# A change to a kernel

A Trainium2 kernel in raw Bass. Each change is traced through the code before it is run; then its result is given, and at the end why.

## The inputs

From the reference program:

~~~python
kernel_name = 'mk_xattn_ffn_d4_seqx_r8_1e4b64'
~~~

The reference program's inputs, by name, type and shape:

~~~text
x: float32 [4, 256, 256]
ctx_1024: float32 [4, 256, 128]
L0_xattn_Wq: float32 [256, 2048]
L0_xattn_Wk: float32 [128, 2048]
L0_xattn_Wv: float32 [128, 2048]
L0_xattn_Wo: float32 [2048, 256]
L0_xattn_gq: float32 [128]
L0_xattn_gk: float32 [128]
L0_ffn_w_gate: float32 [1024, 256]
L0_ffn_w_up: float32 [1024, 256]
L0_ffn_w_down: float32 [256, 1024]
L1_xattn_Wq: float32 [128, 128]
L1_xattn_bq: float32 [128]
L1_xattn_Wk: float32 [128, 128]
L1_xattn_bk: float32 [128]
L1_ffn_w_gate: float32 [1024, 256]
L1_ffn_w_up: float32 [1024, 256]
L1_ffn_w_down: float32 [256, 1024]
L2_xattn_Wq: float32 [256, 256]
L2_xattn_bq: float32 [256]
L2_xattn_Wk: float32 [128, 256]
L2_xattn_bk: float32 [256]
L2_xattn_Wv: float32 [128, 256]
L2_xattn_bv: float32 [256]
L2_xattn_Wkv_dca: float32 [128, 512]
L2_xattn_bkv_dca: float32 [512]
L2_xattn_qn_w: float32 [16]
L2_xattn_qn_b: float32 [16]
L2_xattn_kn_w: float32 [16]
L2_xattn_kn_b: float32 [16]
L2_xattn_kn_dca_w: float32 [16]
L2_xattn_kn_dca_b: float32 [16]
L2_xattn_Wo: float32 [256, 256]
L2_xattn_bo: float32 [256]
L2_ffn_lut: float32 [16]
L2_ffn_gate_idx: int32 [688, 256]
L2_ffn_up_idx: int32 [688, 256]
L2_ffn_down_idx: int32 [256, 688]
L3_xattn_in_proj_w: float32 [256, 128]
L3_xattn_conv_w: float32 [256, 1, 4]
L3_xattn_conv_b: float32 [256]
L3_xattn_x_proj_w: float32 [40, 256]
L3_xattn_dt_proj_w: float32 [256, 8]
L3_xattn_dt_proj_b: float32 [256]
L3_xattn_A_log: float32 [256, 16]
L3_xattn_D: float32 [256]
L3_ffn_SU_ug: float32 [256]
L3_ffn_SU_dp: float32 [1024]
L3_ffn_Wscale_ug: float32 [2048]
L3_ffn_Wscale_dp: float32 [256]
L3_ffn_W_up: float32 [1024, 256]
L3_ffn_W_gate: float32 [1024, 256]
L3_ffn_W_down: float32 [256, 1024]
~~~

## The kernel

This version passes the check below. Parts that the changes do not touch are left out, as marked.

~~~python
from contextlib import ExitStack
import concourse.bass as bass
from concourse import mybir
F32 = mybir.dt.float32
BF16 = mybir.dt.bfloat16
FP8 = mybir.dt.float8e4
I32 = mybir.dt.int32
U32 = mybir.dt.uint32
ALU = mybir.AluOpType
ACT = mybir.ActivationFunctionType
AX = mybir.AxisListType
P = 128
B, S, DIM, CDIM = 4, 256, 256, 128
T = B * S
NT = T // P
TPH = NT // 2
HALF = T // 2
KD = DIM // P
H0, D0 = 16, 128
FF = 1024
FC = FF // P
# ... lines 22 to 26 left out
STK = 6 * HD2
HPB = 4
VW = 2 * (HD2 + 1)
NST, DTR, TAPS = 16, 8, 4
LN_EPS, RMS_EPS, QK_EPS = 1e-5, 1e-5, 1e-6
EXPO = 0x7F800000
TINY = 2.0 ** -100
BLK = 32
def first_one(n):
    return isinstance(n, int) and n == 0
def build(nc, a, out, stop=99):
    with ExitStack() as ctx:
        def sb(name, shape, dt=F32):
            return ctx.enter_context(nc.sbuf_tensor(name, shape, dt))
        def sem(name):
            return ctx.enter_context(nc.semaphore(name))
        PS = ctx.enter_context(nc.psum_tensor("PS", [P, 8, 512], F32))
        def bank(i):
            return PS[:, i, :]
        PRJ = PS[:, 0:2, :].rearrange("p a n -> p (a n)")
        S_BANK, PT_BANK, O_BANK, W_BANK, SSM_BANK = 2, 4, 5, 6, 7
        X = sb("X", [P, NT, DIM])
# ... lines 49 to 56 left out
        identb = sb("identb", [P, P], BF16)
        ones = sb("ones", [P, 1])
        ctxT = sb("ctxT", [P, T])
        regA = sb("regA", [P, 14336])
        regB = sb("regB", [P, 14336])
# ... lines 62 to 81 left out
        tA = carve(regA)
# ... lines 83 to 89 left out
        ksq = tA(NT, P)
# ... lines 91 to 96 stand in the diff
        rq = [sb(f"rq{i}", [P, NT]) for i in range(2)]
# ... lines 98 to 105 left out
        u3 = tB(2, B, S)
        dt3 = tB(2, B, S)
        du3 = tB(2, B, S)
        dA = tB(2, B, S)
        dBu = tB(2, B, S)
        hs = tB(2, B, S)
        prod = tB(2, B, S)
        y3 = sb("y3", [P, 2, B, S])
        tC = carve(regC)
# ... lines 115 to 121 stand in the diff
        xpT = sb("xpT", [P, 2, DTR + 3 * 2 * NST])
        dtwT = sb("dtwT", [DTR, DIM])
        dtb = sb("dtb", [P, 2])
        A3 = sb("A3", [P, 2, NST])
        D3 = sb("D3", [P, 2])
        dtl = sb("dtl", [DTR, T])
        bc3 = sb("bc3", [96, T], BF16)
# ... lines 129 to 139 stand in the diff
        x8 = tA(TPH, DIM, dt=FP8)
# ... lines 141 to 147 left out
        tA = carve(regA)
# ... lines 149 to 158 left out
        tA = carve(regA)
# ... lines 160 to 190 left out
        LP = (2 * NG + ND) // LUT_PIECES
# ... lines 192 to 196 left out
        tA = carve(regA)
# ... lines 198 to 205 left out
        ld_x, ld_ctx, ld_c, ld_s = sem("ld_x"), sem("ld_ctx"), sem("ld_c"), sem("ld_s")
        w0_ld, wo_ld = [sem("w0_ld0"), sem("w0_ld1")], [sem("wo_ld0"), sem("wo_ld1")]
        const_set, identb_set, sel_set = sem("const_set"), sem("identb_set"), sem("sel_set")
        dvc, plc, acc_ = sem("dve_chain"), sem("pool_chain"), sem("act_chain")
# ... lines 210 to 213 left out
        ksq_done, kss_done, rk_done, kn_done = sem("ksq_done"), sem("kss_done"), sem("rk_done"), sem("kn_done")
        qsq_done, qss_done, rq_done = sem("qsq_done"), sem("qss_done"), sem("rq_done")
        s_mm, nb_done, exp_done, pn_done = sem("s_mm"), sem("nb_done"), sem("exp_done"), sem("pn_done")
        t_mm, pt_evac, o_mm, o_evac, w_mm, w_add = (
# ... lines 218 to 230 stand in the diff
        qk1_mm, qk1_out, e1_mm, nb1_done, exp1, pn1, at_tr, at_out, x1_mm, x1_add = (
            sem(n) for n in ("qk1_mm", "qk1_out", "e1_mm", "nb1_done", "exp1", "pn1", "at_tr", "at_out", "x1_mm", "x1_add"))
        guf_mm, siluf, gated, df_mm, df_add = (sem(n) for n in ("guf_mm", "siluf", "gated", "df_mm", "df_add"))
        kv2_mm, kv2_out, ctr2, sq2, var2, dev2 = (sem(n) for n in ("kv2_mm", "kv2_out", "ctr2", "sq2", "var2", "dev2"))
# ... lines 235 to 255 left out
        STEPS2 = B * H2
# ... lines 257 to 275 stand in the diff
                at = KD * P
                sp.dma_start(w0[par][:, at:at + P], a["Wk0"][:, bass.ds(h * P, P)]).then_inc(w0_ld[par], 16)
# ... lines 278 to 285 stand in the diff
                for par in range(2):
                    sp.wait_ge(q_mm, hp * 2 + (par - 1))
# ... lines 288 to 297 stand in the diff
            sp.dma_start(mask[:, :], a["mask"]).then_inc(ld_2, 16)
            sp.dma_start(lut[:, :], a["lut"].to_broadcast([P, LUT])).then_inc(ld_i2, 16)
# ... lines 300 to 305 stand in the diff
                sp.dma_start(tile, a[name]).then_inc(ld_2, 16)
            for tile, name, n in ((bkv2[:, 0:DIM], "bk2", DIM), (bkv2[:, DIM:], "bv2", DIM), (bdca2, "bdca2", 2 * DIM),
                                  (bq2, "bq2", DIM), (bo2, "bo2", DIM)):
                sp.dma_start(tile, a[name].to_broadcast([P, n])).then_inc(ld_2, 16)
# ... lines 310 to 331 left out
        def _(pool):
            chain = [0]
            def link(ins, base=0):
                chain[0] += 1
                ins.then_inc(plc, 1)
                pool.wait_ge(plc, base + chain[0])
# ... lines 338 to 353 stand in the diff
                                   kraw[:, 4 * j:4 * j + 4, :], ALU.mult).then_inc(ksq_done, 1)
            def key_scale(h, j):
                pool.wait_ge(kss_done, h * 2 + (j + 1))
                pool.tensor_tensor(rk[:, 4 * j:4 * j + 4], kss[:, 4 * j:4 * j + 4], neghalf[:, 0:4],
                                   ALU.pow).then_inc(rk_done, 1)
# ... lines 359 to 361 left out
            def query_scale(h, par):
# ... lines 363 to 405 stand in the diff
                    pool.wait_ge(ld_2, 16 * 13)
                    pool.wait_ge(kv2_out, 12)
                    pool.tensor_tensor(shiftw, shift0[:, 0:H2].unsqueeze(2).to_broadcast([STK, H2, S]),
                                       shift0[:, H2:].unsqueeze(1).to_broadcast([STK, H2, S]), ALU.mult).then_inc(shift_set, 1)
# ... lines 410 to 412 left out
            for st in range(3):
                step = 1 << st
                src = bf[st % 2].rearrange("p (g two s) n -> p g two s n", two=2, s=step)
                dst = bf[(st + 1) % 2].rearrange("p (g two s) n -> p g two s n", two=2, s=step)
# ... lines 417 to 425 left out
        def _(act):
            def ln_out(n):
                act.wait_ge(ln_T, TRANSPOSED.index(n) + 1)
# ... lines 429 to 459 stand in the diff
                         bank(1).rearrange("p (t d) -> p t d", t=4)).then_inc(v_evac, 1)
            def query_out(h, par):
                act.wait_ge(q_mm, h + 1)
                act.copy(qT[par][:, :], PRJ).then_inc(q_evac, 1)
            def key_out(h, par):
# ... lines 465 to 472 stand in the diff
            def exp_scores(g, par, b):
                act.wait_ge(nb_done, g + 1)
                i = b % 2
                for q in range(2):
                    act.activation(p0[i][:, q, :], bank(S_BANK + i)[:, q * S:(q + 1) * S], ACT.Exp,
                                   bias=nb0[:, i, q:q + 1], scale=rq[par][:, 2 * b + q:2 * b + q + 1],
                                   accum_out=ls0[:, i, q:q + 1]).then_inc(exp_done, 1)
            def probs_out(g, i):
                act.wait_ge(t_mm, g + 1)
                act.copy(pT0[i][:, :, :], bank(PT_BANK).rearrange("p (k q) -> p k q", k=2)).then_inc(pt_evac, 1)
# ... lines 483 to 489 stand in the diff
            key_out(0, 0)
            def pair(hp, first, last):
                for par in range(2):
                    h = hp * 2 + par
                    more = not (last and par == 1)
                    for b in range(B):
                        s = 4 * par + b
                        g = hp * 8 + s
                        if not (first and s < 1):
                            probs_out(hp * 8 + (s - 1), (b + 1) % 2)
# ... lines 500 to 507 stand in the diff
                            elif b == 2:
                                query_out(h + 1, 1 - par)
                            else:
                                key_out(h + 1, 1 - par)
# ... lines 512 to 653 left out
        def _(dve):
            chain = [0]
            base = [0]
            def link(ins):
                chain[0] += 1
                ins.then_inc(dvc, 1)
                dve.wait_ge(dvc, base[0] + chain[0])
# ... lines 661 to 680 left out
# ... lines 681 to 687 stand in the diff
                    ins = dve.scalar_tensor_tensor(prod[:, c, :, :], xpad[:, c, :, j:j + S], convw[:, c, j:j + 1],
                                                   prod[:, c, :, :], ALU.mult, ALU.add)
# ... lines 690 to 719 stand in the diff
# ... lines 720 to 752 left out
            def state_in(n, i):
                dve.wait_ge(ssm_mm, n * 4 + (i + 1))
                v = lambda x: x.rearrange("p c b l -> p c (b l)")[:, :, i * HALF:(i + 1) * HALF]
                dve.tensor_tensor(v(dBu), v(du3), bank(SSM_BANK).unsqueeze(1).to_broadcast([P, 2, HALF]),
# ... lines 757 to 779 stand in the diff
                    more = not (last and par == 1)
                    for b in range(B):
# ... lines 782 to 794 stand in the diff
                            elif b == 2:
                                keys_norm(h + 1, 0)
                                keys_ss(h + 1, 1)
                                keys_norm(h + 1, 1)
                        probs_norm(g, b % 2)
                        if not (first and s < 3):
                            add_out(hp * 8 + (s - 3), (b + 1) % B)
                        if more:
                            if b < 2:
                                keys_raw(h + 1, b)
# ... lines 805 to 811 stand in the diff
                pair(hp, False, False)
                assert chain[0] - start == LINKS, (chain[0] - start, LINKS)
            base[0] = LINKS * (H0 // 2 - 3)
# ... lines 815 to 840 stand in the diff
                link(dve.tensor_reduce(amax, blocks(src), AX.X, ALU.max, apply_absolute_value=True))
# ... lines 842 to 847 left out
            def ffn0_gated(tt):
# ... lines 849 to 857 left out
                quantize(h0[tt % 2], mx_am[:, 0:n], mx_s[:, 0:n], mx_i[:, 0:n], h0[tt % 2], h8, hq[tt % 2], hq_done)
# ... lines 859 to 865 stand in the diff
# ... lines 866 to 1077 left out
            for b in range(B + 1):
                for h in range(H2 if b < B else WO2 + 1):
# ... lines 1080 to 1092 left out
                    if h == WO2 and b:
# ... lines 1094 to 1096 left out
                        dve.tensor_tensor(xt, xt, bank(0).rearrange("p (t n) -> p t n", t=2), ALU.add).then_inc(wo2_add, 1)
# ... lines 1098 to 1103 stand in the diff
                dve.wait_ge(sx_done, hf + 1)
# ... lines 1105 to 1128 left out
            ffn(2)
# ... lines 1130 to 1137 stand in the diff
                              start=True, stop=True).then_inc(in_mm, 1)
            def ln_transpose(n):
# ... lines 1140 to 1144 left out
                        last = pe.transpose(bank(k)[:, t * P:(t + 1) * P], xn[:, t, k * P:(k + 1) * P], ident[:, :])
# ... lines 1146 to 1164 stand in the diff
                if j == 0:
# ... lines 1166 to 1176 left out
            def project_q(h, par):
                pe.wait_ge(v_evac, h * 2 + 2)
                pe.wait_ge(kraw_done, h * 2 + 2)
                for i in range(2):
                    for c in range(KD):
                        last = pe.matmul(bank(i), w0[par][:, c * P:(c + 1) * P], xnT[:, c, i * HALF:(i + 1) * HALF],
                                         start=c == 0, stop=c == KD - 1)
                last.then_inc(q_mm, 1)
# ... lines 1185 to 1225 left out
            def output(g, par, b):
# ... lines 1227 to 1231 left out
                for q in range(2):
                    last = pe.matmul(bank(W_BANK)[:, q * DIM:(q + 1) * DIM], oT0[b % 2][:, q * P:(q + 1) * P],
# ... lines 1234 to 1247 stand in the diff
            project_q(0, 0)
            transpose_k(0)
            query_norms(0)
            def pair(hp, first, last):
                for par in range(2):
                    h = hp * 2 + par
                    more = not (last and par == 1)
                    for b in range(B):
                        s = 4 * par + b
                        g = hp * 8 + s
# ... lines 1258 to 1267 stand in the diff
                            output(hp * 8 + (s - 3), par if b >= 3 else 1 - par, (b + 1) % B)
                        if more:
                            if b < 2:
                                project_kv(h + 1, 1 - par, b)
                            elif b == 2:
                                project_q(h + 1, 1 - par)
# ... lines 1274 to 1281 stand in the diff
            pair(H0 // 2 - 1, False, True)
# ... lines 1283 to 1285 left out
            output(G - 3, 1, 1)
# ... lines 1287 to 1308 stand in the diff
# ... lines 1309 to 1316 left out
            def ffn0_down(tt):
# ... lines 1318 to 1326 left out
                for c in range(FC):
                    last = pe.matmul(bank(6 + tt % 2)[:, 0:DIM], hqT[tt % 2][:, c, :], wdT0[:, c, :], start=c == 0, stop=c == FC - 1)
# ... lines 1329 to 1335 stand in the diff
                    for t in range(TPH):
# ... lines 1337 to 1614 left out
    sel = np.tile(np.eye(2 * NST, dtype=np.float32), (3, 1))
# ... lines 1616 to 1621 left out
    part, head, extra = np.meshgrid(np.arange(3), np.arange(H2), np.arange(2), indexing="ij")
# ... lines 1623 to 1640 left out
~~~

## The check

Each version is built for the chip and then run in the instruction-level simulator with its race detector on. The run must end, and the outputs must be finite and agree with the reference within bounds. A version can fail by a data race, a semaphore race, a deadlock, NaN or inf, wrong values, a read of memory that it has not written, or a refusal by the build. The simulator fills memory that was never written with NaN and refuses most reads of bytes that still belong to an earlier tile.

## Change 1, to the kernel above

~~~diff
--- before.py
+++ after.py
@@ -91,6 +91,8 @@
         p0 = [tA(2, S) for _ in range(2)]
         pT0 = [tA(2, S) for _ in range(2)]
         oT0 = [tA(S) for _ in range(2)]
+        QP = 3 * FF * KD // (H0 // 2 - 2)
+        mx_c = tA(QP)
         kss = sb("kss", [P, NT])
         rk = sb("rk", [P, NT])
         qss = sb("qss", [P, NT])
@@ -115,7 +117,7 @@
         xpad = tC(2, B, S + TAPS - 1)
         bcr = tC(T)[0:96, :]
         sel0 = tC(2 * NST)[0:96, :]
-        sp_y, sp_w, sp_s, sp_r = dA, dBu, hs, prod
+        sp_y, sp_w, sp_l, sp_e_ = dA, dBu, hs, prod
         inwT = sb("inwT", [P, DIM])
         convw = sb("convw", [P, 2, TAPS])
         convb = sb("convb", [P, 2])
@@ -129,11 +131,10 @@
         tD = carve(regD)
         sel = tD(2 * NST, P, dt=BF16)[0:96]
         raw0 = regC[:, 0:3 * FF * KD]
-        mx_c = regB[:, 0:FF * KD]
-        mx_am = sb("mx_am", [P, 3 * FF * KD // BLK])
-        mx_s = sb("mx_s", [P, 3 * FF * KD // BLK])
-        mx_i = sb("mx_i", [P, 3 * FF * KD // BLK])
-        wn0 = regB[:, FF * KD:FF * KD + 3 * FF * KD // 2].bitcast(BF16)
+        mx_am = sb("mx_am", [P, QP // BLK])
+        mx_s = sb("mx_s", [P, QP // BLK])
+        mx_i = sb("mx_i", [P, QP // BLK])
+        wn0 = raw0.bitcast(BF16).rearrange("p (s two n) -> p s two n", two=2, n=QP)[:, :, 0, :]
         wgT0, wuT0, wdT0 = tD(KD, FF, dt=BF16), tD(KD, FF, dt=BF16), tD(FC, DIM, dt=BF16)
         tA = carve(regA)
         xv = tA(TPH, DIM)
@@ -218,13 +219,13 @@
             sem(n) for n in ("t_mm", "pt_evac", "o_mm", "o_evac", "w_mm", "w_add"))
         ssm_mm, ssm_use, dA_done, scan_done, prod_done, y_done = (
             sem(n) for n in ("ssm_mm", "ssm_use", "dA_done", "scan_done", "prod_done", "y_done"))
-        in_mm, in_evac, conv_done, u_done, xp_mm, xp_used, dtl_done, dt_mm, dt_used, sp_x, sp_e, dt_done, bc_done, du_done, An_done = (
+        in_mm, in_evac, conv_done, u_done, xp_mm, xp_used, dtl_done, dt_mm, dt_used, sp_x, sp_e, sp_ln, dt_done, bc_done, du_done, An_done = (
             sem(n) for n in ("in_mm", "in_evac", "conv_done", "u_done", "xp_mm", "xp_used", "dtl_done", "dt_mm",
-                             "dt_used", "sp_x", "sp_e", "dt_done", "bc_done", "du_done", "An_done"))
+                             "dt_used", "sp_x", "sp_e", "sp_ln", "dt_done", "bc_done", "du_done", "An_done"))
         ld_raw, ld_1, ld_f1, ld_2, ld_i2, ld_3, ld_f3 = (
             sem(n) for n in ("ld_raw", "ld_1", "ld_f1", "ld_2", "ld_i2", "ld_3", "ld_f3"))
-        mxw_inv, mxw_v, mxw_c, mxw_q, mxw_clip, mxw_done, wt_tr, wt_out = (
-            sem(n) for n in ("mxw_inv", "mxw_v", "mxw_c", "mxw_q", "mxw_clip", "mxw_done", "wt_tr", "wt_out"))
+        mxw_inv, mxw_v, mxw_c, mxw_sum, mxw_q, mxw_clip, mxw_done, wt_tr, wt_out = (
+            sem(n) for n in ("mxw_inv", "mxw_v", "mxw_c", "mxw_sum", "mxw_q", "mxw_clip", "mxw_done", "wt_tr", "wt_out"))
         xq_done, xq_tr, xqT_done, gu0_mm, silu0, h0_done, hq_done, hq_tr, hqT_done, d0_mm, d0_add = (
             sem(n) for n in ("xq_done", "xq_tr", "xqT_done", "gu0_mm", "silu0", "h0_done", "hq_done", "hq_tr",
                              "hqT_done", "d0_mm", "d0_add"))
@@ -257,19 +258,12 @@
         block = ctx.enter_context(nc.Block())
         @block.sync
         def _(sp):
+            sp.dma_start(ctxT[:, :], a["ctxT"]).then_inc(ld_ctx, 16)
+            sp.dma_start(inwT[:], a["inwT"]).then_inc(ld_ctx, 16)
             sp.dma_start(X[:, :, :], a["x"].rearrange("(t p) d -> p t d", p=P)).then_inc(ld_x, 16)
             sp.dma_start(ident[:, :], a["ident"]).then_inc(ld_c, 16)
             sp.dma_start(gq[:, :], a["gq"]).then_inc(ld_c, 16)
             sp.dma_start(gk[:, :], a["gk"]).then_inc(ld_c, 16)
-            sp.dma_start(ctxT[:, :], a["ctxT"]).then_inc(ld_ctx, 16)
-            for tile, name in ((inwT, "inwT"), (convw, "convw"), (convb, "convb"), (dtwT, "dtwT"),
-                               (dtb, "dtb"), (A3, "A_log"), (D3, "D")):
-                sp.dma_start(tile[:], a[name]).then_inc(ld_s, 16)
-            sp.dma_start(xpT[:, :, 0:DTR], a["xpT"][:, :, 0:DTR]).then_inc(ld_s, 16)
-            for r in range(3):
-                at = DTR + r * 2 * NST
-                sp.dma_start(xpT[:, :, at:at + 2 * NST], a["xpT"][:, :, DTR:]).then_inc(ld_s, 16)
-            sp.dma_start(sel0, a["sel"]).then_inc(ld_s, 16)
             def load_qkv(par, h):
                 for c in range(KD):
                     sp.dma_start(w0[par][:, c * P:(c + 1) * P], a["Wq0"][:, c, bass.ds(h * P, P)]).then_inc(w0_ld[par], 16)
@@ -278,8 +272,15 @@
                 sp.dma_start(w0[par][:, at + P:], a["Wv0"][:, bass.ds(h * P, P)]).then_inc(w0_ld[par], 16)
             def load_wo(par, h):
                 sp.dma_start(wo0[par][:, :], a["Wo0"][bass.ds(h * P, P), :]).then_inc(wo_ld[par], 16)
-            for par in range(2):
-                load_qkv(par, par)
+            load_qkv(0, 0)
+            for tile, name in ((convw, "convw"), (convb, "convb"), (dtwT, "dtwT"), (dtb, "dtb"), (A3, "A_log"), (D3, "D")):
+                sp.dma_start(tile[:], a[name]).then_inc(ld_s, 16)
+            sp.dma_start(xpT[:, :, 0:DTR], a["xpT"][:, :, 0:DTR]).then_inc(ld_s, 16)
+            for r in range(3):
+                at = DTR + r * 2 * NST
+                sp.dma_start(xpT[:, :, at:at + 2 * NST], a["xpT"][:, :, DTR:]).then_inc(ld_s, 16)
+            sp.dma_start(sel0, a["sel"]).then_inc(ld_s, 16)
+            load_qkv(1, 1)
             for par in range(2):
                 load_wo(par, par)
             with sp.Fori(1, H0 // 2) as hp:
@@ -288,10 +289,6 @@
                     load_qkv(par, hp * 2 + par)
                     sp.wait_ge(w_mm, hp * 8 + (4 * par - 4))
                     load_wo(par, hp * 2 + par)
-            sp.wait_ge(bc_done, 2)
-            sp.wait_ge(sel_set, 1)
-            for i, name in enumerate(("wg0", "wu0", "wd0")):
-                sp.dma_start(raw0[:, i * FF * KD:(i + 1) * FF * KD], a[name]).then_inc(ld_raw, 16)
             sp.dma_start(bq1[:, :], a["bq1"]).then_inc(ld_1, 16)
             sp.dma_start(bk1[:, :], a["bk1"]).then_inc(ld_1, 16)
             sp.dma_start(ln2[:, :, :], a["ln2"].rearrange("(o n) d -> o n d", o=1).to_broadcast([P, 6, HD2])).then_inc(ld_2, 16)
@@ -300,6 +297,7 @@
             for tile, name in ((su_ug, "su_ug"), (su_dp, "su_dp"), (ws3, "ws3")):
                 sp.dma_start(tile[:, :], a[name]).then_inc(ld_3, 16)
             sp.wait_ge(wt_out, 6)
+            sp.wait_ge(y_done, NST + 3)
             for tile, name in ((wf_g, "wg1"), (wf_u, "wu1"), (wf_d, "wd1")):
                 sp.dma_start(tile, a[name]).then_inc(ld_f1, 16)
             for tile, name in ((wq2, "wq2"), (wkv2[:, 0:DIM], "wk2"), (wkv2[:, DIM:], "wv2"), (wdca2, "wdca2"), (wo2, "wo2")):
@@ -338,16 +336,14 @@
             pool.memset(neghalf[:, :], -0.5).then_inc(const_set, 1)
             pool.memset(ones[:, :], 1.0).then_inc(const_set, 1)
             pool.memset(xpad[:, :, :, 0:TAPS - 1], 0.0).then_inc(const_set, 1)
-            pool.memset(y3[:, :, :, :], 0.0).then_inc(const_set, 1)
+            pool.memset(y3[:, :, :, :], 0.0).then_inc(y_done, 1)
             def ln_pow(n):
                 pool.wait_ge(ln_mv, n + 1)
                 link(pool.tensor_scalar(veps[:, :], mv[:, :, 1], LN_EPS, None, ALU.add))
                 pool.tensor_tensor(rstd[:, :], veps[:, :], neghalf[:, 0:TPH], ALU.pow).then_inc(ln_rstd, 1)
-            pool.wait_ge(const_set, 4)
+            pool.wait_ge(const_set, 3)
             for n in range(2):
                 ln_pow(n)
-            pool.wait_ge(dt_done, 1)
-            pool.tensor_tensor(du3[:, :, :, :], dt3[:, :, :, :], u3[:, :, :, :], ALU.mult).then_inc(du_done, 1)
             def key_squares(h, j):
                 pool.wait_ge(kraw_done, h * 2 + (j + 1))
                 pool.tensor_tensor(ksq[:, 4 * j:4 * j + 4, :], kraw[:, 4 * j:4 * j + 4, :],
@@ -363,43 +359,55 @@
                 pool.wait_ge(qss_done, h + 1)
                 pool.tensor_tensor(rq[par][:, :], qss[:, :], neghalf[:, 0:NT], ALU.pow).then_inc(rq_done, 1)
             def scan_sum(n):
-                pool.wait_ge(ssm_use, n * 4 + 4)
-                if not first_one(n):
-                    pool.wait_ge(y_done, n)
-                pool.tensor_tensor(y3[:, :, :, :], y3[:, :, :, :], prod4, ALU.add).then_inc(y_done, 1)
-            prod4 = prod[:, :, :, :]
-            def project(h, par):
-                key_squares(h, 0)
-                key_scale(h, 0)
-                key_squares(h, 1)
-                key_scale(h, 1)
+                pool.wait_ge(ssm_use, n * 4 + 5)
+                pool.wait_ge(y_done, n + 1)
+                pool.tensor_tensor(y3[:, :, :, :], y3[:, :, :, :], prod[:, :, :, :], ALU.add).then_inc(y_done, 1)
+            def project_k(h):
+                for j in range(2):
+                    key_squares(h, j)
+                    key_scale(h, j)
+            def project_q(h, par):
                 query_squares(h, par)
                 query_scale(h, par)
-            def pair(hp, last):
+            blocks = lambda v: v.rearrange("p (n k) -> p n k", k=BLK)
+            wide = lambda v: v[:, :].unsqueeze(2).to_broadcast([P, QP // BLK, BLK])
+            def quantize_weights(hp, par):
+                part = raw0[:, bass.ds(hp * QP - QP, QP)]
+                if par == 0:
+                    pool.wait_ge(mxw_inv, hp * 1)
+                    pool.tensor_tensor(blocks(part), blocks(part), wide(mx_i), ALU.mult).then_inc(mxw_v, 1)
+                else:
+                    pool.wait_ge(mxw_c, hp * 1)
+                    pool.tensor_tensor(part, part, mx_c, ALU.add).then_inc(mxw_sum, 1)
+                    pool.wait_ge(mxw_sum, hp * 1)
+                    pool.tensor_tensor(part, part, mx_c, ALU.subtract).then_inc(mxw_q, 1)
+            def scale_weights(hp):
+                part = raw0[:, bass.ds(hp * QP - QP, QP)]
+                to = raw0.bitcast(BF16)[:, bass.ds(hp * (2 * QP) - 2 * QP, QP)]
+                pool.wait_ge(mxw_clip, hp * 1)
+                pool.tensor_tensor(blocks(to), blocks(part), wide(mx_s), ALU.mult).then_inc(mxw_done, 1)
+            project_k(0)
+            project_q(0, 0)
+            project_k(1)
+            project_q(1, 1)
+            project_k(2)
+            pool.wait_ge(dt_done, 1)
+            pool.tensor_tensor(du3[:, :, :, :], dt3[:, :, :, :], u3[:, :, :, :], ALU.mult).then_inc(du_done, 1)
+            project_q(2, 0)
+            pool.sem_inc(mxw_done, 1)
+            with pool.Fori(1, H0 // 2 - 1) as hp:
                 for par in range(2):
-                    h = hp * 2 + par
-                    if not (last and par == 1):
-                        project(h + 1, 1 - par)
-                    scan_sum(h)
-            project(0, 0)
-            pair(0, False)
-            with pool.Fori(1, H0 // 2 - 1) as hp:
-                pair(hp, False)
-            pair(H0 // 2 - 1, True)
-            base_links = chain[0]
-            blocks = lambda v: v.rearrange("p (n k) -> p n k", k=BLK)
-            N3 = FF * KD
-            for i in range(3):
-                part = raw0[:, i * N3:(i + 1) * N3]
-                sc = slice(i * N3 // BLK, (i + 1) * N3 // BLK)
-                wide = lambda v: v[:, sc].unsqueeze(2).to_broadcast([P, N3 // BLK, BLK])
-                pool.wait_ge(mxw_inv, 1)
-                pool.tensor_tensor(blocks(part), blocks(part), wide(mx_i), ALU.mult).then_inc(mxw_v, 1)
-                pool.wait_ge(mxw_c, i + 1)
-                link(pool.tensor_tensor(part, part, mx_c, ALU.add))
-                pool.tensor_tensor(part, part, mx_c, ALU.subtract).then_inc(mxw_q, 1)
-                pool.wait_ge(mxw_clip, i + 1)
-                pool.tensor_tensor(blocks(wn0[:, i * N3:(i + 1) * N3]), blocks(part), wide(mx_s), ALU.mult).then_inc(mxw_done, 1)
+                    quantize_weights(hp, par)
+                    project_k(hp * 2 + (par + 1))
+                    project_q(hp * 2 + (par + 1), 1 - par)
+                    if par == 1:
+                        scale_weights(hp)
+                    scan_sum(hp * 2 + (par - 2))
+            project_k(H0 - 1)
+            scan_sum(H0 - 4)
+            project_q(H0 - 1, 1)
+            for n in range(H0 - 3, H0):
+                scan_sum(n)
             for n in range(2, 10):
                 ln_pow(n)
                 if n == 7:
@@ -429,31 +437,44 @@
                 for k in range(KD):
                     last = act.copy(xnT[:, k, (n % 2) * HALF:(n % 2 + 1) * HALF], bank(k))
                 last.then_inc(xnT_done, 1)
-            act.wait_ge(const_set, 4)
+            act.wait_ge(const_set, 3)
             for c in range(2):
                 for b2 in range(2):
                     act.wait_ge(in_mm, 2 * c + b2 + 1)
                     act.copy(xpad[:, c, 2 * b2:2 * b2 + 2, TAPS - 1:], bank(4 + 2 * c + b2).rearrange("p (b l) -> p b l", b=2)).then_inc(in_evac, 1)
             for n in range(2):
                 ln_out(n)
-            act.wait_ge(ld_s, 16 * 12)
+            act.wait_ge(ld_s, 16 * 11)
             act.copy(sel[:, :, :], sel0.unsqueeze(2).to_broadcast([96, 2 * NST, P])).then_inc(sel_set, 1)
             for c in range(2):
                 act.wait_ge(conv_done, c + 1)
                 act.activation(u3[:, c, :, :], prod[:, c, :, :], ACT.Silu, bias=convb[:, c:c + 1]).then_inc(u_done, 1)
-            for i in range(2):
-                act.wait_ge(xp_mm, 2 * i + 1)
-                act.copy(dtl[:, i * 512:(i + 1) * 512], bank(4 + i)[0:DTR, :]).then_inc(dtl_done, 1)
-            for c in range(2):
-                for i in range(2):
-                    act.wait_ge(dt_mm, 2 * c + i + 1)
-                    act.activation(dt3[:, c, 2 * i:2 * i + 2, :], bank(4 + 2 * c + i).rearrange("p (b l) -> p b l", b=2), ACT.Identity,
-                                   bias=dtb[:, c:c + 1]).then_inc(dt_used, 1)
-            act.wait_ge(dt_used, 4)
-            act.activation(sp_y[:, :, :, :], dt3[:, :, :, :], ACT.Abs).then_inc(acc_, 1)
-            act.wait_ge(acc_, 1)
-            act.activation(sp_y[:, :, :, :], sp_y[:, :, :, :], ACT.Exp, scale=-1.0).then_inc(sp_e, 1)
-            act.activation(A3[:, :, :], A3[:, :, :], ACT.Exp).then_inc(sp_e, 1)
+            def scan_prepare(s):
+                if s == 0:
+                    for i in range(2):
+                        act.wait_ge(xp_mm, i + 1)
+                        act.copy(dtl[:, i * 512:(i + 1) * 512], bank(SSM_BANK)[0:DTR, :]).then_inc(dtl_done, 1)
+                elif s <= 2:
+                    c = s - 1
+                    for i in range(2):
+                        act.wait_ge(dt_mm, 2 * c + i + 1)
+                        act.activation(dt3[:, c, 2 * i:2 * i + 2, :], bank(SSM_BANK).rearrange("p (b l) -> p b l", b=2),
+                                       ACT.Identity, bias=dtb[:, c:c + 1]).then_inc(dt_used, 1)
+                elif s == 3:
+                    act.wait_ge(dt_used, 4)
+                    act.activation(sp_y[:, :, :, :], dt3[:, :, :, :], ACT.Abs).then_inc(acc_, 1)
+                    act.wait_ge(acc_, 1)
+                    act.activation(sp_y[:, :, :, :], sp_y[:, :, :, :], ACT.Exp, scale=-1.0).then_inc(sp_e, 1)
+                    act.activation(A3[:, :, :], A3[:, :, :], ACT.Exp).then_inc(sp_e, 1)
+                    act.wait_ge(bc_done, 2)
+                    for i, name in enumerate(("wg0", "wu0", "wd0")):
+                        act.dma_start(raw0[:, i * FF * KD:(i + 1) * FF * KD], a[name]).then_inc(ld_raw, 16)
+                elif s == 4:
+                    act.wait_ge(sp_x, 1)
+                    act.activation(sp_l[:, :, :, :], sp_w[:, :, :, :], ACT.Ln).then_inc(sp_ln, 1)
+                elif s == 7:
+                    act.wait_ge(dt_done, 1)
+                    act.wait_ge(An_done, 1)
             def value_out(h, par, j):
                 act.wait_ge(kv_mm, h * 2 + (j + 1))
                 act.copy(v0[par][:, 4 * j:4 * j + 4, :],
@@ -465,8 +486,7 @@
                 act.wait_ge(kT_tr, h + 1)
                 act.activation(kT[par][:, :], PRJ, ACT.Copy, scale=gqk[:, 0:1]).then_inc(kT_evac, 1)
             def decay(n):
-                if not first_one(n):
-                    act.wait_ge(scan_done, n)
+                act.wait_ge(scan_done, n + 1)
                 for c in range(2):
                     act.activation(dA[:, c, :, 1:], dt3[:, c, :, 1:], ACT.Exp,
                                    scale=A3[:, c, bass.ds(n, 1)]).then_inc(dA_done, 1)
@@ -483,7 +503,6 @@
             def heads_out(g, i):
                 act.wait_ge(o_mm, g + 1)
                 act.copy(oT0[i][:, :], bank(O_BANK)[:, 0:S]).then_inc(o_evac, 1)
-            act.wait_ge(An_done, 1)
             for j in range(2):
                 value_out(0, 0, j)
             query_out(0, 0)
@@ -500,8 +519,13 @@
                         exp_scores(g, par, b)
                         if not (first and s < 2):
                             heads_out(hp * 8 + (s - 2), b % 2)
-                        if b == 0:
-                            decay(h)
+                        if first:
+                            scan_prepare(s)
+                        elif last:
+                            if b % 2 == 0:
+                                decay(H0 - 4 + 2 * par + b // 2)
+                        elif b == 0:
+                            decay(hp * 2 + (par - 2))
                         if more:
                             if b < 2:
                                 value_out(h + 1, 1 - par, b)
@@ -681,7 +705,7 @@
             for n in range(2):
                 layer_norm(n)
             dve.wait_ge(in_evac, 4)
-            dve.wait_ge(ld_s, 16 * 12)
+            dve.wait_ge(ld_s, 16 * 11)
             for c in range(2):
                 link(dve.tensor_scalar(prod[:, c, :, :], xpad[:, c, :, 0:S], convw[:, c, 0:1], None, ALU.mult))
                 for j in range(1, TAPS):
@@ -690,30 +714,36 @@
                     if j < TAPS - 1:
                         link(ins)
                 ins.then_inc(conv_done, 1)
-            for i in range(2):
-                dve.wait_ge(xp_mm, 2 * i + 2)
-                cols = slice(i * 512, (i + 1) * 512)
-                src = bank(6 + i)[0:96, :]
-                link(dve.tensor_copy(bc3[:, cols], src))
-                link(dve.tensor_tensor(bcr[:, cols], src, bc3[:, cols], ALU.subtract))
-                dve.tensor_copy(bc3[32:64, cols], bcr[32:64, cols])
-                link(dve.tensor_copy(bc3[64:96, cols], bcr[64:96, cols]))
-                link(dve.tensor_tensor(bcr[64:96, cols], bcr[64:96, cols], bc3[64:96, cols], ALU.subtract))
-                dve.tensor_copy(bc3[64:96, cols], bcr[64:96, cols]).then_inc(bc_done, 1)
-            dve.wait_ge(sp_e, 2)
-            link(dve.tensor_scalar(sp_r[:, :, :, :], sp_y[:, :, :, :], 2.0, None, ALU.add))
-            link(dve.reciprocal(sp_r[:, :, :, :], sp_r[:, :, :, :]))
-            link(dve.tensor_tensor(sp_y[:, :, :, :], sp_y[:, :, :, :], sp_r[:, :, :, :], ALU.mult))
-            link(dve.tensor_tensor(sp_w[:, :, :, :], sp_y[:, :, :, :], sp_y[:, :, :, :], ALU.mult))
             flat = lambda v: v.rearrange("p c b l -> p (c b l)")
-            link(dve.tensor_scalar(sp_s[:, :, :, :], sp_w[:, :, :, :], 1.0 / 15, None, ALU.mult))
-            for k in (13, 11, 9, 7, 5, 3):
-                link(dve.scalar_tensor_tensor(flat(sp_s), flat(sp_s), 1.0 / k, flat(sp_w), ALU.add, ALU.mult))
-            link(dve.scalar_tensor_tensor(flat(sp_s), flat(sp_s), 1.0, flat(sp_y), ALU.add, ALU.mult))
-            link(dve.tensor_scalar(flat(dt3), flat(dt3), 0.0, None, ALU.max))
-            link(dve.scalar_tensor_tensor(flat(dt3), flat(sp_s), 2.0, flat(dt3), ALU.mult, ALU.add))
-            dve.memset(dA[:, :, :, 0:1], 0.0).then_inc(dt_done, 1)
-            dve.tensor_scalar(A3[:, :, :], A3[:, :, :], -1.0, None, ALU.mult).then_inc(An_done, 1)
+            def scan_prepare(s):
+                if s == 3:
+                    for i in range(2):
+                        dve.wait_ge(xp_mm, 2 + i + 1)
+                        cols = slice(i * 512, (i + 1) * 512)
+                        src = bank(SSM_BANK)[0:96, :]
+                        link(dve.tensor_copy(bc3[:, cols], src))
+                        link(dve.tensor_tensor(bcr[:, cols], src, bc3[:, cols], ALU.subtract))
+                        dve.tensor_copy(bc3[32:64, cols], bcr[32:64, cols])
+                        link(dve.tensor_copy(bc3[64:96, cols], bcr[64:96, cols]))
+                        link(dve.tensor_tensor(bcr[64:96, cols], bcr[64:96, cols], bc3[64:96, cols], ALU.subtract))
+                        dve.tensor_copy(bc3[64:96, cols], bcr[64:96, cols]).then_inc(bc_done, 1)
+                elif s == 4:
+                    dve.wait_ge(sp_e, 2)
+                    dve.tensor_scalar(A3[:, :, :], A3[:, :, :], -1.0, None, ALU.mult).then_inc(An_done, 1)
+                    dve.tensor_scalar(flat(sp_w), flat(sp_y), 1.0, None, ALU.add).then_inc(sp_x, 1)
+                    dve.wait_ge(sp_x, 1)
+                    link(dve.scalar_tensor_tensor(flat(sp_e_), flat(sp_w), -1.0, flat(sp_y), ALU.add, ALU.subtract))
+                    dve.memset(dA[:, :, :, 0:1], 0.0).then_inc(scan_done, 1)
+                elif s == 5:
+                    dve.wait_ge(sp_ln, 1)
+                    link(dve.scalar_tensor_tensor(flat(dt3), flat(dt3), 0.0, flat(sp_l), ALU.max, ALU.add))
+                    dve.wait_ge(bc_done, 2)
+                    dve.tensor_tensor(flat(dt3), flat(dt3), flat(sp_e_), ALU.subtract).then_inc(dt_done, 1)
+                elif s == 6:
+                    dve.wait_ge(dt_done, 1)
+                    dve.sem_inc(ssm_use, 1)
+                elif s == 7:
+                    dve.wait_ge(du_done, 1)
             def keys_raw(h, j):
                 dve.wait_ge(kv_mm, h * 2 + (j + 1))
                 dve.tensor_copy(kraw[:, 4 * j:4 * j + 4, :],
@@ -757,23 +787,38 @@
                                   ALU.mult).then_inc(ssm_use, 1)
             def state_scan(n):
                 dve.wait_ge(dA_done, n * 2 + 2)
-                dve.wait_ge(ssm_use, n * 4 + 2)
+                dve.wait_ge(ssm_use, n * 4 + 3)
                 dve.tensor_tensor_scan(flat(hs), flat(dA), flat(dBu), 0.0, ALU.mult, ALU.add).then_inc(scan_done, 1)
             def state_out(n, i):
                 dve.wait_ge(ssm_mm, n * 4 + (i + 3))
-                dve.wait_ge(scan_done, n + 1)
-                if i == 0 and not first_one(n):
-                    dve.wait_ge(y_done, n)
+                dve.wait_ge(scan_done, n + 2)
+                if i == 0:
+                    dve.wait_ge(y_done, n + 1)
                 v = lambda x: x.rearrange("p c b l -> p c (b l)")[:, :, i * HALF:(i + 1) * HALF]
                 ins = dve.tensor_tensor(v(prod), v(hs), bank(SSM_BANK).unsqueeze(1).to_broadcast([P, 2, HALF]), ALU.mult)
                 ins.then_inc(ssm_use, 1)
-            dve.wait_ge(du_done, 1)
             for j in range(2):
                 keys_raw(0, j)
                 keys_ss(0, j)
                 keys_norm(0, j)
             query_ss(0)
-            LINKS = 2 * (2 * B + 2)
+            blocks = lambda v: v.rearrange("p (n k) -> p n k", k=BLK)
+            def quantize_weights(hp, s):
+                part = raw0[:, bass.ds(hp * QP - QP, QP)]
+                if s == 0:
+                    dve.wait_ge(mxw_done, hp * 1)
+                    link(dve.tensor_reduce(mx_am[:, :], blocks(part), AX.X, ALU.max, apply_absolute_value=True))
+                    link(dve.tensor_scalar(mx_am[:, :].bitcast(I32), mx_am[:, :].bitcast(I32), EXPO, None, ALU.bitwise_and))
+                    link(dve.tensor_scalar(mx_s[:, :], mx_am[:, :], TINY, 0.25, ALU.max, ALU.mult))
+                    dve.reciprocal(mx_i[:, :], mx_s[:, :]).then_inc(mxw_inv, 1)
+                elif s == 2:
+                    dve.wait_ge(mxw_v, hp * 1)
+                    link(dve.tensor_scalar(mx_c.bitcast(I32), part.bitcast(I32), EXPO, None, ALU.bitwise_and))
+                    dve.tensor_scalar(mx_c, mx_c, 1.0, 1.5 * 2.0 ** 22, ALU.max, ALU.mult).then_inc(mxw_c, 1)
+                elif s == 5:
+                    dve.wait_ge(mxw_q, hp * 1)
+                    dve.tensor_scalar(part, part, 6.0, -6.0, ALU.min, ALU.max).then_inc(mxw_clip, 1)
+            LINKS = 2 * (2 * B + 2) + 4
             def pair(hp, first, last):
                 for par in range(2):
                     h = hp * 2 + par
@@ -782,13 +827,24 @@
                         s = 4 * par + b
                         g = hp * 8 + s
                         score_max(g, h, par, b)
-                        if b < 2:
-                            state_in(h, b)
-                        elif b == 2:
-                            state_scan(h)
+                        if first:
+                            scan_prepare(s)
+                        elif last:
+                            n = H0 - 4 + 2 * par + b // 2
+                            for i in range(2):
+                                (state_out if b % 2 else state_in)(n, i)
+                            if b % 2 == 0:
+                                state_scan(n)
                         else:
-                            state_out(h, 0)
-                            state_out(h, 1)
+                            n = hp * 2 + (par - 2)
+                            if b < 2:
+                                state_in(n, b)
+                            elif b == 2:
+                                state_scan(n)
+                            else:
+                                state_out(n, 0)
+                                state_out(n, 1)
+                            quantize_weights(hp, s)
                         if more:
                             if b == 1:
                                 keys_ss(h + 1, 0)
@@ -805,7 +861,7 @@
                             if b == 3:
                                 query_ss(h + 1)
             pair(0, True, False)
-            per_pair = chain[0]
+            dve.wait_ge(ld_raw, 48)
             with dve.Fori(1, H0 // 2 - 1) as hp:
                 start = chain[0]
                 base[0] = hp * LINKS - LINKS
@@ -815,26 +871,10 @@
             pair(H0 // 2 - 1, False, True)
             for b in range(1, B):
                 add_out(4 * H0 - B + b, b)
-            dve.wait_ge(y_done, NST)
+            dve.wait_ge(y_done, NST + 1)
             for c in range(2):
-                last = dve.scalar_tensor_tensor(y3[:, c, :, :], u3[:, c, :, :], D3[:, c:c + 1], y3[:, c, :, :], ALU.mult, ALU.add)
-            link(last)
-            blocks = lambda v: v.rearrange("p (n k) -> p n k", k=BLK)
-            N3 = FF * KD
-            dve.wait_ge(ld_raw, 48)
-            link(dve.tensor_reduce(mx_am[:, :], blocks(raw0), AX.X, ALU.max, apply_absolute_value=True))
-            link(dve.tensor_scalar(mx_am[:, :].bitcast(I32), mx_am[:, :].bitcast(I32), EXPO, None, ALU.bitwise_and))
-            link(dve.tensor_scalar(mx_s[:, :], mx_am[:, :], TINY, 0.25, ALU.max, ALU.mult))
-            dve.reciprocal(mx_i[:, :], mx_s[:, :]).then_inc(mxw_inv, 1)
-            for i in range(3):
-                part = raw0[:, i * N3:(i + 1) * N3]
-                dve.wait_ge(mxw_v, i + 1)
-                if i:
-                    dve.wait_ge(mxw_q, i)
-                link(dve.tensor_scalar(mx_c.bitcast(I32), part.bitcast(I32), EXPO, None, ALU.bitwise_and))
-                dve.tensor_scalar(mx_c, mx_c, 1.0, 1.5 * 2.0 ** 22, ALU.max, ALU.mult).then_inc(mxw_c, 1)
-                dve.wait_ge(mxw_q, i + 1)
-                dve.tensor_scalar(part, part, 6.0, -6.0, ALU.min, ALU.max).then_inc(mxw_clip, 1)
+                dve.scalar_tensor_tensor(y3[:, c, :, :], u3[:, c, :, :], D3[:, c:c + 1], y3[:, c, :, :],
+                                         ALU.mult, ALU.add).then_inc(y_done, 1)
             def quantize(src, amax, scale, inv, v, f8, dst, done):
                 n = src.shape[-1] // BLK
                 wide = lambda s: s.unsqueeze(2).to_broadcast([P, n, BLK])
@@ -859,7 +899,6 @@
             def ffn0_add(tt):
                 dve.wait_ge(d0_mm, tt + 1)
                 dve.tensor_tensor(X[:, tt, :], X[:, tt, :], bank(6 + tt % 2)[:, 0:DIM], ALU.add).then_inc(d0_add, 1)
-            dve.wait_ge(mxw_done, 3)
             for hf in range(2):
                 layer_norm(2 + hf)
                 dve.wait_ge(ln_xn, 3 + hf)
@@ -1098,6 +1137,7 @@
             dve.wait_ge(wo2_add, B)
             layer_norm(10)
             ffn(1)
+            dve.wait_ge(y_done, NST + 3)
             dve.wait_ge(df_add, TPH * 4)
             for hf in range(2):
                 layer_norm(12 + hf)
@@ -1130,8 +1170,7 @@
         @block.tensor
         def _(pe):
             pe.wait_ge(ld_c, 48)
-            pe.wait_ge(ld_s, 16 * 12)
-            pe.wait_ge(ld_ctx, 16)
+            pe.wait_ge(ld_ctx, 32)
             for c in range(2):
                 for i in range(2):
                     pe.matmul(bank(4 + 2 * c + i), inwT[:, c * P:(c + 1) * P], ctxT[:, i * 512:(i + 1) * 512],
@@ -1146,19 +1185,26 @@
                 last.then_inc(ln_T, 1)
             for n in range(2):
                 ln_transpose(n)
-            pe.wait_ge(u_done, 2)
-            for i in range(2):
-                pe.wait_ge(in_evac, 4)
-                for lo, rows, to in ((0, DTR, 4 + i), (DTR, 96, 6 + i)):
+            def scan_prepare(s, i):
+                if s == 0 or s == 3:
+                    if i:
+                        pe.wait_ge(dtl_done if s == 0 else bc_done, 1)
+                    elif s == 0:
+                        pe.wait_ge(u_done, 2)
+                        pe.wait_ge(in_evac, 4)
+                    else:
+                        pe.wait_ge(dt_used, 4)
+                    lo, rows = (0, DTR) if s == 0 else (DTR, 96)
                     for c in range(2):
-                        last = pe.matmul(bank(to)[0:rows, :], xpT[:, c, lo:lo + rows],
-                                         u3[:, c, 2 * i:2 * i + 2, :], start=c == 0, stop=c == 1)
+                        last = pe.matmul(bank(SSM_BANK)[0:rows, :], xpT[:, c, lo:lo + rows], u3[:, c, 2 * i:2 * i + 2, :],
+                                         start=c == 0, stop=c == 1)
                     last.then_inc(xp_mm, 1)
-            pe.wait_ge(dtl_done, 2)
-            pe.wait_ge(bc_done, 2)
-            for c in range(2):
-                for i in range(2):
-                    pe.matmul(bank(4 + 2 * c + i), dtwT[:, c * P:(c + 1) * P], dtl[:, i * 512:(i + 1) * 512],
+                elif s <= 2:
+                    c = s - 1
+                    pe.wait_ge(dtl_done, 2)
+                    if 2 * c + i:
+                        pe.wait_ge(dt_used, 2 * c + i)
+                    pe.matmul(bank(SSM_BANK), dtwT[:, c * P:(c + 1) * P], dtl[:, i * 512:(i + 1) * 512],
                               start=True, stop=True).then_inc(dt_mm, 1)
             WK = KD * P
             def project_kv(h, par, j):
@@ -1234,14 +1280,14 @@
                                      wo0[par][:, :], start=True, stop=True)
                 last.then_inc(w_mm, 1)
             def broadcast_state(n, i):
-                if not (i == 0 and first_one(n)):
-                    pe.wait_ge(ssm_use, n * 4 + i)
+                pe.wait_ge(ssm_use, n * 4 + (i + 1))
                 col = n + (NST if i >= 2 else 0)
                 pe.matmul(bank(SSM_BANK), sel[:, bass.ds(col, 1), :].rearrange("k a p -> k (a p)"),
                           bc3[:, (i % 2) * HALF:(i % 2 + 1) * HALF],
                           start=True, stop=True).then_inc(ssm_mm, 1)
             pe.wait_ge(xnT_done, 2)
-            pe.wait_ge(dt_used, 4)
+            pe.wait_ge(in_evac, 4)
+            pe.wait_ge(ld_s, 16 * 11)
             pe.wait_ge(sel_set, 1)
             for j in range(2):
                 project_kv(0, 0, j)
@@ -1258,10 +1304,15 @@
                         scores(g, h, par, b)
                         if not (first and s < 1):
                             probs_transpose(hp * 8 + (s - 1), (b + 1) % 2)
-                        if b < 2:
-                            broadcast_state(h, b)
+                        n = H0 - 4 + 2 * par + b // 2 if last else hp * 2 + (par - 2)
+                        if first:
+                            scan_prepare(s, 0)
+                        elif last:
+                            broadcast_state(n, b % 2 * 2)
+                        elif b < 2:
+                            broadcast_state(n, b)
                         elif b == 3:
-                            broadcast_state(h, 2)
+                            broadcast_state(n, 2)
                         if not (first and s < 2):
                             heads(hp * 8 + (s - 2), par if b >= 2 else 1 - par, (b + 2) % B, h + 1)
                         if not (first and s < 3):
@@ -1274,8 +1325,12 @@
                             else:
                                 transpose_k(h + 1)
                                 query_norms(h + 1)
-                        if b == 3:
-                            broadcast_state(h, 3)
+                        if first:
+                            scan_prepare(s, 1)
+                        elif last:
+                            broadcast_state(n, b % 2 * 2 + 1)
+                        elif b == 3:
+                            broadcast_state(n, 3)
             pair(0, True, False)
             with pe.Fori(1, H0 // 2 - 1) as hp:
                 pair(hp, False, False)
@@ -1287,22 +1342,22 @@
             heads(G - 1, 1, 3, H0)
             output(G - 2, 1, 2)
             output(G - 1, 1, 3)
-            pe.wait_ge(mxw_done, 3)
+            pe.wait_ge(mxw_done, H0 // 2 - 1)
             pe.wait_ge(exp_done, 2 * G)
             pe.wait_ge(identb_set, 1)
-            wn = wn0.rearrange("p (i n) -> p i n", i=3)
             for i, n in enumerate((KD, KD, FC)):
-                w = wn[:, i, :].rearrange("p (o h) -> p o h", o=FC if n == KD else KD)
+                w = lambda o, c: wn0[:, 2 * i + o // 4, (o % 4) * DIM + c * P:(o % 4) * DIM + (c + 1) * P] if n == KD else \
+                    wn0[:, 2 * i + o, c * P:(c + 1) * P]
                 for j in range(2):
                     if i:
                         pe.wait_ge(wt_out, 2 * (i - 1) + j + 1)
                     dst = bank(2 + j).bitcast(BF16)
                     for o in range(FC):
                         if n == KD:
-                            last = pe.transpose(dst[:, o * P:(o + 1) * P], w[:, o, j * P:(j + 1) * P], identb[:, :])
+                            last = pe.transpose(dst[:, o * P:(o + 1) * P], w(o, j), identb[:, :])
                         else:
                             c = 4 * j + o // 2
-                            last = pe.transpose(dst[:, o * P:(o + 1) * P], w[:, o % 2, c * P:(c + 1) * P], identb[:, :])
+                            last = pe.transpose(dst[:, o * P:(o + 1) * P], w(o % 2, c), identb[:, :])
                     last.then_inc(wt_tr, 1)
             def ffn0_gate_up(tt):
                 for nb in range(2):
@@ -1329,7 +1384,7 @@
                 last.then_inc(d0_mm, 1)
             pe.wait_ge(wt_out, 6)
             pe.wait_ge(w_add, G)
-            pe.wait_ge(ssm_use, 4 * NST)
+            pe.wait_ge(ssm_use, 4 * NST + 1)
             for hf in range(2):
                 pe.wait_ge(xq_done, hf + 1)
                 for k in range(KD):
~~~

### Trace

1. The diff, in order.
 - regA gains `QP = 3*1024*2//6 = 1024` and `mx_c = tA(1024)`.
 - The softplus aliases become sp_l = hs and sp_e_ = prod. `mx_am/mx_s/mx_i` shrink to 32 columns. `wn0` becomes the even 1024-element bf16 halves inside raw0 (regC).
 - New semaphores are sp_ln and mxw_sum.
 - SP: inwT moves to ld_ctx (32), ld_s drops to 11 loads, the raw0 loads leave SP, and a y_done wait is added.
 - Pool: the y3 memset moves to y_done, scan_sum shifts by one, the weights are quantized inside the loop, and du moves.
 - ACT: scan_prepare, decay shifted by one pair, and the raw0 DMA.
 - DVE: scan_prepare, shifted states, in-loop quantize, LINKS + 4, and the wait on `mxw_done` removed.
 - PE: scan preparation on SSM_BANK (7), shifted broadcasts, new weight indexing.

2. Load counts. Six tiles, `xpT` once plus three times, and sel0 give 11, matching `16 * 11` on ACT, DVE and PE. ctxT and inwT give 32. PE reads xpT and dtwT only after its ld_s wait, which stands before the pairs. These counts agree.

3. Bank 7 in pair 0.
 - Slot 0: PE writes dtl half 0 (xp_mm 1), ACT copies it (dtl_done 1), and PE half 1 waits for 1.
 - Slots 1 and 2: the first matmul waits `dtl_done, 2`, the others wait dt_used 1, 2, 3.
 - Slot 3: dt_used 4, then bc_done 1 before the second half. Both DVE reads of `src` are linked before that bc_done.
 - broadcast_state(0,0) waits ssm_use 1. That comes from `dve.sem_inc(ssm_use, 1)`, which follows waits on bc_done and dt_done.
 
 The PSUM page asks for engines to be kept apart by bank; every handover here has its wait.

4. Does pair 0 deadlock?
 - ACT slot 0 needs xp_mm 2, at the end of PE slot 0. PE in between does project_kv(1), whose PRJ banks were freed by key_out(0,0) earlier.
 - Slots 1 and 2 need dt_mm 2 and 4, after project_kv and project_q. Those need v_evac and kraw_done of earlier slots.
 - Slot 3 is tight. ACT waits `bc_done, 2` before key_out(1). DVE needs xp_mm 4, which PE issues after transpose_k(1) and query_norms(1).
 - If query_norms waited for kT_evac of head 1, this would be a cycle. Its body is left out.
 - The printed call `heads(..., h + 1)` ending in `H0`, and the copy of only `bank(O_BANK)[:, 0:S]`, indicate that the norms sit in the free half of bank 5. There the needed evacuation is heads_out, which ACT issues before scan_prepare(3). No printed line makes a cycle, but this part is inferred.

5. Softplus buffers. ACT writes exp(-|x|) to dA, then sp_e 2.
 - DVE writes w = 1+y to dBu (sp_x), and ACT Ln writes hs (sp_ln).
 - DVE forms e = (w-1)-y in prod, linked, and only then runs memset on column 0 of dA.
 - dt = max(x,0) + ln w - e. This is the compensated softplus; its error is far below fp32 scale.
 - prod last held the convolution, read by Silu. u_done reaches DVE through PE's `u_done, 2` and xp_mm.
 - dA is rewritten by decay(0) after scan_done 1, the memset, which follows the link. This is ordered.

6. State counts, first trips. ssm_use = 1 + 4 per state.
 - broadcast(0,0..3) waits 1..4, state_scan(0) waits 3 and scan_sum(0) waits 5.
 - scan_done is 1 after the memset; decay(n) waits n+1 and state_out waits n+2.
 - y_done is 1 after the memset; scan_sum(n) waits n+1 and state_out(n,0) waits n+1.
 
 A middle trip, hp=3 par=1, has n=5 on PE, ACT, DVE and Pool alike. hp=6 par=1 gives n=11. The last pair does 12, 13, 14 and 15, two slots each. Pool does scan_sum 12, then 13 to 15, for a total of 17 = `NST + 1`. DVE then adds two, making 19 = `NST + 3`. PE's final 65 fits 1+64. No wait has two rival sources: DVE increments y_done only after 17.

7. Last-pair cycle? DVE slot 0 waits at state_in(12,1) for broadcast(12,1), at the end of PE slot 0. PE's work in between needs only earlier DVE slots. In slot 3, PE query_norms(15) needs Pool project_q(15). Pool first does scan_sum(12), satisfied by DVE slot 1 with ssm_use 53. state_out(13,0) waits y_done 14, from that same scan_sum(12). decay(13) needs scan 12, from slot 0. This closes.

8. Pool order in pair 0 and the loop.
 - Pool reaches du after project_k(2), needing keys_ss(2,1) in DVE slot 6. DVE waits du_done only in slot 7, and query_ss(2) comes after that. No cycle.
 - Loop hp: s=0 waits mxw_done hp. `pool.sem_inc` gives 1, and scale_weights(hp-1) gives the next.
 - Slot 2 needs mxw_v, Pool's first action. Slot 5 needs mxw_q, which Pool reaches after scan_sum(2hp-2), fed by slot 3.
 - scale_weights needs the clip of slot 5 and comes after project_q, whose qss arrives in slot 7. state_out in slot 7 needs y_done from scan_sum(2hp-2) only.
 - mxw_done ends at 1+6 = 7 = `H0 // 2 - 1`.

9. Link count. Four links are added per pair (three at s=0, one at s=2), and `LINKS` gains 4, to 24. After six trips the base is 24*5 = 120, the right correction for a body traced once.

10. raw0 over xpad, bcr, sel0. The DMA waits bc_done 2, which covers bcr. xpad was read before conv_done. The old wait on sel_set is gone, and ACT's own copy of sel0 is not ordered by queue order alone. However PE waits `sel_set, 1` before any xp_mm, DVE waits xp_mm, and bc_done follows, so the chain closes it. DVE waits ld_raw 48 before the loop, and Pool follows through mxw_inv.

11. Quantizing buffers. mx_c is rewritten at s=2 after mxw_q of the previous trip. mx_s is rewritten after mxw_done, mx_i after mxw_v. The in-place scale reads fp32 element e at byte 4e and writes bf16 at 2e of the same slice, so writes trail the reads. The next slice starts at 4096 bytes and is untouched.
 Removed DVE wait on `mxw_done`: is mx_s still being read when FFN0 rewrites it? DVE waits `y_done, NST + 1`, met by scan_sum(15), which Pool runs after scale_weights(6). Per the GPSIMD page an instruction completes once all eight cores are done, and each core runs its shares in sequence. This covers it. h0 has 1024 columns, so n=32 fits.

12. Weight indices. The old element i*2048 + o*256 + c*128 maps to slice 2i + o//4, offset (o%4)*256 + c*128. For wd, o*1024 + c*128 maps to slice 2i+o. Both match. SP's later loads wait wt_out 6 and y_done 19, so neither wn0 nor u3 is overwritten early by those loads.

13. Legality and space. Pool's new operands are SBUF only. The 4 KiB in regA cannot be totalled because carve lines are left out. Separate SBUF tiles shrink.

14. No fault follows from the printed lines. The riskiest new access is the ACT raw0 DMA over sel0 and bcr, closed by `act.wait_ge(bc_done, 2)` through PE's sel_set wait. The remaining doubts are the left-out query_norms waits and the regA total. The forecast is a pass.

Verdict before the run: it passes the check (chance of passing: 77 in 100).

### Result

The version passed the check.

## Why change 1 passed

A near version failed with a data race:

~~~text
RaceCondition: Single-core race (core 0)
WRITE(mx_s) without proper synchronization with prior op READ(mx_s) which is Pool instruction #50, but this WRITE is only synchronized with Pool instructions through #48.
Prior Instruction I-315 :  PL TensorTensor out=[dt.bfloat16@regC_set:R[Pool_tmp_322][[12288, 128], [1, 1024]]] in=[dt.float32@regC_set:R[Pool_tmp_246][[6144, 128], [1, 1024]], dt.float32@mx_s_set:[[32, 128], [1, 32], [0, 32]]] op=AluOpType.mult  update:S[mxw_done]++1
[cut]
~~~

From that version to this one (the hunks that bear on the fault; 8 others are left out):

~~~diff
--- before.py
+++ after.py
@@ -394,4 +395,5 @@
             pool.tensor_tensor(du3[:, :, :, :], dt3[:, :, :, :], u3[:, :, :, :], ALU.mult).then_inc(du_done, 1)
             project_q(2, 0)
+            pool.sem_inc(mxw_done, 1)
             with pool.Fori(1, H0 // 2 - 1) as hp:
                 for par in range(2):
@@ -399,6 +401,7 @@
                     project_k(hp * 2 + (par + 1))
                     project_q(hp * 2 + (par + 1), 1 - par)
+                    if par == 1:
+                        scale_weights(hp)
                     scan_sum(hp * 2 + (par - 2))
-                scale_weights(hp)
             project_k(H0 - 1)
             scan_sum(H0 - 4)
@@ -804,4 +807,5 @@
                 part = raw0[:, bass.ds(hp * QP - QP, QP)]
                 if s == 0:
+                    dve.wait_ge(mxw_done, hp * 1)
                     link(dve.tensor_reduce(mx_am[:, :], blocks(part), AX.X, ALU.max, apply_absolute_value=True))
                     link(dve.tensor_scalar(mx_am[:, :].bitcast(I32), mx_am[:, :].bitcast(I32), EXPO, None, ALU.bitwise_and))
@@ -1339,5 +1343,5 @@
             output(G - 2, 1, 2)
             output(G - 1, 1, 3)
-            pe.wait_ge(mxw_done, H0 // 2 - 2)
+            pe.wait_ge(mxw_done, H0 // 2 - 1)
             pe.wait_ge(exp_done, 2 * G)
             pe.wait_ge(identb_set, 1)
~~~

The place easiest to break is `mx_s`, a single buffer reused on every trip. Pool's `scale_weights(hp)` reads it near the end of a trip, and DVE rewrites it at `s == 0` of the next.

The line that keeps it right is `dve.wait_ge(mxw_done, hp * 1)`. `pool.sem_inc(mxw_done, 1)` meets trip 1. In trip hp the count hp then needs hp - 1 finished scales, so the previous trip's read is complete before DVE writes. The seed and six scales make 7, which PE awaits with `H0 // 2 - 1`.

The near version had neither the seed nor that DVE wait, and PE awaited `H0 // 2 - 2`, or 6. Its message names a Pool multiply that reads `mx_s` and updates `mxw_done`, Pool instruction #50, while the write was ordered only through #48. The writing instruction is cut off; it is likely the next trip's `mx_s` write. There the scale followed `scan_sum`. The new version also moves it ahead, but DVE's next slot 0 has no wait on that `scan_sum`, so by the code the move alone would not order the pair (not run).

The deciding rule comes from the message: a write needs synchronization that covers the earlier read.

On a chip. No chip run of this version is shown, and a pass in the simulator leaves that open.

The trace in hindsight. The forecast was right. Step 11 decided it with "mx_s is rewritten after mxw_done", and step 8 counted the seed and the final 7 correctly. Step 14 nevertheless ranked the raw0 DMA as riskiest.

Step 5 is false where it says the softplus "error is far below fp32 scale". With 1+y = w-e, subtracting e in place of e/w leaves e(1-1/w). Near w = 2, with e up to 2^-24, that is about 2^-25, roughly half an fp32 step of ln w. It is small and the check accepts it.

Step 4 rested on the left-out `query_norms` waits, and step 13 could not total regA. The pass settles both for this version: no hang appeared and the build accepted the space.

To carry over. When a scale buffer written by one engine and read by another moves into a loop, check that the next trip's write waits for the previous trip's last read, and, where the first trip's wait needs a seed, as `hp * 1` does here, that it is seeded and later thresholds count the seed.
